# One metaformer block: spectral attention, Fourier mixer, layer norms, sigmoid recurrence

A Trainium2 kernel in raw Bass, and a series of changes to it. Each change is traced through the code, then its result is given.

The kernel runs one program per engine in a single block, and semaphores that each engine waits on order the accesses to the shared SBUF tensors and the eight banks of `PS`. The attention part builds scores, probabilities and a mixing matrix `cft` from small matmuls and transposes, many of them in bank 6 of `PS`. The first mixer stage walks 32 groups of four columns of `x_t`: each group is copied into one of the `MIX_RING` = 5 slots of `x_mix` by gpsimd (even groups), the vector engine (groups 1, 5, 9, ...) or the scalar engine (groups 3, 7, 11, ...). The tensor engine multiplies each slot by `acft` into banks 4 to 7 and raises `mix_filled`; the scalar engine drains each bank into `a0`, and `mix_filled` also frees ring slots. Later loops apply the Gelu stage and the second layer norm, and a chunked sigmoid recurrence over `y_s` alternates tensor, vector and scalar engines.

## The inputs

The reference program's inputs, by name, type and shape:

~~~text
x: float32 [4, 32, 128, 128]
L0_conv_key_w: float32 [1, 16, 16, 9, 2]
L0_conv_key_skip_w: float32 [1, 16]
L0_conv_key_skip_b: float32 [16]
L0_conv_query_w: float32 [1, 16, 16, 9, 2]
L0_conv_query_skip_w: float32 [1, 16]
L0_conv_query_skip_b: float32 [16]
L0_conv_value_w: float32 [1, 16, 16, 9, 2]
L0_conv_value_skip_w: float32 [1, 16]
L0_conv_value_skip_b: float32 [16]
L0_conv_proj_w: float32 [16, 1, 32, 17, 2]
L0_conv_proj_skip_w: float32 [16, 1]
L0_conv_proj_skip_b: float32 [1]
L0_conv_norm1_g: float32 [1]
L0_conv_norm1_b: float32 [1]
L0_conv_attn_norm_g: float32 [1]
L0_conv_attn_norm_b: float32 [1]
L0_conv_norm2_g: float32 [1]
L0_conv_norm2_b: float32 [1]
L0_conv_mixer_w1: float32 [1, 1, 32, 17, 2]
L0_conv_mixer_skip_w1: float32 [1, 1]
L0_conv_mixer_skip_b1: float32 [1]
L0_conv_mixer_norm_g1: float32 [1]
L0_conv_mixer_norm_b1: float32 [1]
L0_conv_mixer_w2: float32 [1, 1, 32, 17, 2]
L0_conv_mixer_skip_w2: float32 [1, 1]
L0_conv_mixer_skip_b2: float32 [1]
L0_conv_mixer_norm_g2: float32 [1]
L0_conv_mixer_norm_b2: float32 [1]
L0_conv_mixer_out_g: float32 [1]
L0_conv_mixer_out_b: float32 [1]
L0_ffn_W: float32 [128, 128]
L0_ffn_V: float32 [128, 128]
L0_ffn_gamma: float32 [128]
L0_ffn_beta: float32 [128]
~~~

## The kernel

This version passes the check below. Parts that the changes do not touch are left out, as marked.

~~~python
from contextlib import ExitStack
import numpy as np
import concourse.bass as bass
from concourse import mybir
F32 = mybir.dt.float32
I32 = mybir.dt.int32
ALU = mybir.AluOpType
ACT = mybir.ActivationFunctionType
AX = mybir.AxisListType
NT, H, W = 128, 128, 128
NB, TB = 4, 32
NH, HG = 16, 4
MH, MW = 32, 16
MODES = MW * 2 * MH
LH, LW = 16, 8
NF = 65
PIX = H * W
LN_C_EPS, EPS = 1e-6, 1e-5
XC = 8
XR = H // XC
LN_POOL = 9
G4 = NT // 4
# ... lines 23 to 27 left out
MIX_RING = 5
MIX_ACT = 4
LAG_LN, LAG_TR, LAG_MV, LAG_W, LAG_WX, LAG_BN = 6, 7, 8, 9, 10, 12
STEPS, BURN = 16, 8
GUESS = 0.5
Q = H // STEPS
CHUNKS = TB * Q
GR = NB
TOL = 1e-5
FUNCS = [("c", 0), ("c", 32)] + [("c", k) for k in range(1, 32)] + [("s", k) for k in range(1, 33)]
ROWS = [("c", k) for k in range(33)] + [("s", k) for k in range(1, 33)]
SCALARS = ["norm1_g", "attn_norm_g", "attn_norm_b", "norm2_g", "norm2_b", "mixer_norm_g1",
           "mixer_norm_b1", "mixer_norm_g2", "mixer_out_g", "mixer_out_b", "mixer_skip_w1",
           "mixer_skip_b1", "mixer_skip_w2"]
ROW_AT = {n: (i, 1) for i, n in enumerate(SCALARS)}
for _i, _n in enumerate(["query_skip_w", "key_skip_w", "value_skip_w", "proj_skip_w"]):
    ROW_AT[_n] = (len(SCALARS) + NH * _i, NH)
ROW_W = len(SCALARS) + 4 * NH
ROW_AT["mixer_w1"] = (ROW_W, MH * 17 * 2)
ROW_AT["mixer_w2"] = (ROW_W + MH * 17 * 2, MH * 17 * 2)
ROW_N = ROW_W + 2 * MH * 17 * 2
def constants():
    n = np.arange(128)
    def func(f, k):
        a = 2 * np.pi * n * k / 128
        return np.cos(a) if f == "c" else np.sin(a)
    half = np.array([2 ** -0.5 if f == "c" and k in (0, 32) else 1 for f, k in FUNCS])
    basis = np.stack([func(f, k) * (2 ** -0.5 if (f, k) == ("c", 0) else 1) for f, k in ROWS], 1) / 128
    gram = np.stack([func(f, k) for f, k in FUNCS[:64]], 1) / 128 * half[:64] * 16
    edge = np.zeros((128, 2, 64))
    for i, (f, k) in enumerate(FUNCS[:64]):
        edge[:, 0, i] = func(f, k) * half[i]
        edge[:, 1, i] = {"c": 1, "s": -1}[f] * func("s" if f == "c" else "c", k) * half[i]
    edge = edge.reshape(128, 128) / 128 * (8 * 2 ** 0.5)
    h = np.concatenate([np.arange(16), np.arange(-16, 0)])
# ... lines 63 to 94 left out
CONST, CONST_AT = constants()
def metaformer(nc, t, out):
# ... lines 97 to 100 left out
    with ctx:
        def sb(name, shape, dt=F32):
            return ctx.enter_context(nc.sbuf_tensor(name, shape, dt))
        def sem(name):
            return ctx.enter_context(nc.semaphore(name))
        PS = ctx.enter_context(nc.psum_tensor("PS", [128, 8, 512], F32))
        CST = sb("CST", [128, CONST.shape[1]])
        def const(name):
            a, n = CONST_AT[name]
            return CST[:, a:a + n]
# ... lines 111 to 113 left out
        def const_on(name, n):
            a = CONST_AT[name][0]
            return CST[:, a:a + n]
# ... lines 117 to 121 left out
        SML = sb("SML", [128, 2624])
        FLAG = sb("FLAG", [1, 1], I32)
        def flat(a):
            n = 1
            for k in a.shape:
                n *= k
            names = "abcde"[:len(a.shape)]
            v = a.rearrange(" ".join(names) + " -> (" + " ".join(names) + ")") if len(names) > 1 else a
            return v.unsqueeze(0)
        x_t = BIG1[:, :].rearrange("t (h w) -> t h w", w=W)
# ... lines 132 to 159 left out
        PRM = BIG3[:, 12544:12544 + ROW_N]
        gf = BIG3[:, 12416:12544]
        t0 = BIG3[:, 14800:15824]
        prob_t = BIG3[:, 15824:16336].rearrange("p (g t) -> p g t", g=4)
# ... lines 164 to 177 left out
        PROD_AT = [(BIG2, 8192), (BIG2, 9728), (BIG3, 10336), (BIG3, 2144),
                   (BIG2, 6144), (BIG2, 11264), (BIG2, 12800), (BIG2, 14336)]
        def prod(n):
            tile, a = PROD_AT[n % 8]
            return tile[:, a:a + 1536].rearrange("p (w k h) -> p w k h", k=3, h=MH)
        x_mix = BIG3[:, 5632:5632 + 512 * MIX_RING].rearrange("t (k w h) -> t k w h", k=MIX_RING, h=H)
        zt = BIG3[0:64, 0:4096].rearrange("k (t p) -> k t p", p=32)
        ta1 = BIG3[:, 4096:8192].rearrange("k (g n) -> k g n", n=H)
# ... lines 186 to 199 left out
        def wx(g):
            v = BIG3[:, :].rearrange("d (b h t) -> d b h t", b=NB, t=TB)
            return v[:, 4 * g // TB, :, 4 * g % TB:4 * g % TB + 4]
# ... lines 203 to 223 left out
        def s(name):
            if name not in scn:
                scn[name] = len(scn)
                assert len(scn) <= 54
            return sc[:, scn[name]:scn[name] + 1]
        def prm(name):
            a, n = ROW_AT[name]
            return PRM[:, a:a + n]
        def modes(a):
            return a.rearrange("t (w v h) -> t w v h", v=2, h=MH)
        z3_1 = BIG3[:, 4096:5632].rearrange("t (w k h) -> t w k h", k=3, h=MH)
        z3_2 = BIG3[:, 9216:10752].rearrange("t (w k h) -> t w k h", k=3, h=MH)
        wy_rows = nc.dram_tensor("wy_rows", [NH, 3 * MW * MH], F32).ap()
        xn_tok = nc.dram_tensor("xn_rows", [NT, H, W], F32).ap()
        xn_row = xn_tok.rearrange("t h w -> h t w")
        sems = {}
        def S(name):
            if name not in sems:
                sems[name] = sem(name)
            return sems[name]
        def bank(k):
            return PS[:, k, :]
# ... lines 246 to 252 left out
        def four(x, n):
            u, j = n // 2, n % 2
            return x[:, 8 * u:8 * u + 8, :].rearrange("h (a j t) w -> h a j (t w)", a=2, j=2)[:, :, j, :]
        def four_at(n):
            t = 8 * (n // 2) + 2 * (n % 2)
            return [t, t + 1, t + 4, t + 5]
        def columns(g):
            return x_t[:, :, 4 * g:4 * g + 4].rearrange("t h w -> t w h")
        def halves(k):
            return bank(k).rearrange("h (a x) -> h a x", a=2)
        def emptied(e, name, n):
            if (n + 1) // 2:
                e.wait_ge(S(name + "_act"), (n + 1) // 2)
            if n // 2:
                e.wait_ge(S(name + "_dve"), n // 2)
        def empty(e, name, n0, n1, move):
            act = e is scalar_engine
            for n in range(n0, n1):
                if (n % 2 == 0) == act:
                    e.wait_ge(S(name + "_filled"), n + 1)
                    move(e, n).then_inc(S(name + ("_act" if act else "_dve")), 1)
        def copy(e, o, i):
            return e.activation(o, i, ACT.Copy) if e is scalar_engine else e.tensor_copy(o, i)
        def move_rs(e, n):
            k = P1_N[n]
            return copy(e, rs[:, :, P1_T * n:P1_T * n + k],
                        PS[:, n % 4, 0:NF * k].rearrange("w (t f) -> w f t", f=NF))
        def mode_parts():
            v = PS[:, 4:6, :].rearrange("t a (k s v w) -> t s w v (a k)", k=8, s=2, v=2)
            yield slice(0, 16), v[:, 0]
            yield slice(31, 16, -1), v[:, 1, :, :, 1:16]
            yield slice(16, 17), v[:, 1, :, :, 0:1]
        def move_rx(e, n):
            return copy(e, rx[:, 4 * n:4 * n + 4, :].rearrange("f j t -> f (j t)"), bank(n % 4))
        def move_zt(base):
            return lambda e, n: copy(e, zt[:, :, 4 * n:4 * n + 4],
                                     PS[0:64, base + n % 4, :].rearrange("k (p t) -> k t p", p=4))
        def move_ta(ta, base):
            return lambda e, n: copy(e, ta[:, 4 * n:4 * n + 4, :].rearrange("k g n -> k (g n)"),
                                     bank(base + n % 4))
        def move_p2(e, n):
            k = P2_N[n]
            return copy(e, p2[:, :, P2_T * n:P2_T * n + k],
                        PS[:, 6 + n % 2, 0:33 * k].rearrange("w (t f) -> w f t", f=33))
        def move_lnw(e, n):
            return copy(e, ln_w[:, n % 2].rearrange("w (h t) -> w t h", t=4),
                        bank(n % 2).rearrange("w (t h) -> w t h", t=4))
        def at(states, g, j):
            return states[:, :, bass.ds(j, 1), TB * g:TB * g + TB]
        def start(g):
            return start_a[:, :, TB * g:TB * g + TB].unsqueeze(2)
        def sums(g, dj):
            return PS[:, g + GR * dj, 0:Q * TB].rearrange("d (q j t) -> d q j t", q=Q, t=TB)
        def unrolled(n, turn):
            for i in range(1, n):
                turn(i)
        def recur(e, sweep, starts=None, judge=None):
            def looped(n, turn):
                with e.Fori(1, n) as i:
                    turn(i)
# ... lines 313 to 328 left out
        scalar_engine = nc.scalar
        small = ctx.enter_context(nc.allow_non_contiguous_dma("weights' columns"))
        block = ctx.enter_context(nc.Block())
        @block.sync
        def _(sp):
            n = CONST_AT["edge"][0]
            sp.dma_start(CST[:, 0:n], t["const"][:, 0:n]).then_inc(S("basis_in"), 16)
            for c in range(XC):
                tokens = slice(XR * c, XR * c + XR)
                sp.dma_start(x_h[:, tokens, :], x_row[:, tokens, :]).then_inc(S(f"x_in{c}"), 16)
# ... lines 339 to 349 left out
            sp.dma_start(s("beta"), t["beta"].unsqueeze(1)).then_inc(S("w_in"), 16)
            for c in range(XC):
                sp.wait_ge(S("ln_act"), c + 1)
                sp.wait_ge(S("ln_pool"), c + 1)
# ... lines 354 to 372 left out
            sp.wait_ge(S("s_filled"), 1)
            for c in range(XC):
                sp.wait_ge(S(f"xn_out{c}"), 16)
            for c in range(XC):
                rows = slice(XR * c, XR * c + XR)
                sp.dma_start(x_t[:, rows, :], xn_tok[:, rows, :]).then_inc(S("xt_in"), 16)
            sp.wait_ge(S("ma"), 1)
            for g in range(G4):
# ... lines 381 to 389 left out
        SMALL_IN = 10
        @block.gpsimd
        def _(pool):
            seq = [0]
            def link(ins):
                seq[0] += 1
                ins.then_inc(S("pool_seq"), 1)
                pool.wait_ge(S("pool_seq"), seq[0])
            for c in range(XC):
                if c == XC - 2:
                    pool.wait_ge(S("w_in"), 16 * SMALL_IN)
                    for k, (wt, part) in enumerate(((w_qry, 0), (w_qry, 1), (w_key, 0), (w_key, 1))):
# ... lines 402 to 407 left out
                last.then_inc(S("ln_pool"), 1)
            pool.memset(gf, 0.0).then_inc(S("gf_zero"), 1)
            wv, ps = wcp[:, 1952:1953], wcp[:, 1953:1954]
            lows = [slice(0, 8), slice(24, 32)]
            def b(part, lo=None, w=MW):
                v = w_proj[:, :, 1:1 + w, part] if lo is None else w_proj[:, lo, 1:1 + w, part]
                return v.rearrange("n h w -> n w h")
            def a(part, k):
                return w_val[:, 8 * k:8 * k + 8, 1:9, part].rearrange("n h w -> n w h")
            for part in range(2):
                link(pool.tensor_scalar(wy[:, :, 1 + part, :], b(part), wv, None, ALU.mult))
            for k, lo in enumerate(lows):
                tk = wtmp[:, 0:LW, 8 * k:8 * k + 8]
                for part, (p, q, op) in ((0, (0, 0, ALU.add)), (0, (1, 1, ALU.subtract)),
                                      (1, (0, 1, ALU.add)), (1, (1, 0, ALU.add))):
                    o = wy[:, 0:LW, 1 + part, lo]
                    link(pool.tensor_tensor(tk, b(p, lo, LW), a(q, k), ALU.mult))
                    link(pool.tensor_tensor(o, o, tk, op))
                for part in range(2):
                    o = wy[:, 0:LW, 1 + part, lo]
                    link(pool.tensor_scalar(tk, a(part, k), ps, None, ALU.mult))
                    pool.tensor_tensor(o, o, tk, ALU.add).then_inc(S("wy"), 1)
                    pool.wait_ge(S("wy"), 2 * k + part + 1)
            wy_re, wy_im = wy[:, :, 1, :], wy[:, :, 2, :]
            link(pool.tensor_tensor(wy[:, :, 0, :], wy_re, wy_im, ALU.add))
            pool.tensor_scalar(wy[:, :, 0, :], wy[:, :, 0, :], -1.0, None, ALU.mult).then_inc(S("wy3"), 1)
            pool.tensor_tensor(wy_im, wy_im, wy_re, ALU.subtract).then_inc(S("wy3"), 1)
            pool.wait_ge(S("prod"), NH)
            pool.wait_ge(S("xt_in"), 16 * XC)
            for g in range(32):
                if g % 2 == 0:
                    if g >= MIX_RING:
                        pool.wait_ge(S("mix_filled"), g + 1 - MIX_RING)
                    pool.tensor_copy(x_mix[:, g % MIX_RING], columns(g)).then_inc(S("x_mix_pool"), 1)
            pool.wait_ge(S("kap"), 1)
            pool.wait_ge(S("a0"), 32)
            pool.wait_ge(S("mix_filled"), 32)
            for g in range(G4):
                v = slice(4 * g, 4 * g + 4)
                pool.tensor_tensor(m1[:, v, :], a0[:, v, :], kap[:, v].unsqueeze(2).to_broadcast([128, 4, W]),
                                   ALU.mult).then_inc(S("ka0"), 1)
            pool.wait_ge(S("ka0"), 32)
            for g in range(G4):
                pool.wait_ge(S(f"stage_in{g % 3}"), 16 * (g // 3 + 1))
                v = a0[:, 4 * g:4 * g + 4, :]
                pool.tensor_tensor(v, v, stage[:, g % 3, :, :], ALU.add).then_inc(S("xa"), 1)
            pool.wait_ge(S("xa"), G4)
            pool.wait_ge(S("bet"), 1)
            for i in range(G4 + 1):
                if i >= 7 and i % 4 == 3:
                    pool.wait_ge(S("ln2_coef"), (i - 3) // 4)
                if i < G4:
                    v = slice(4 * i, 4 * i + 4)
                    pool.tensor_tensor(m1[:, v, :], m1[:, v, :], bet[:, v].unsqueeze(2).to_broadcast([128, 4, W]),
                                       ALU.mult).then_inc(S("bm1"), 1)
                if i:
                    v = slice(4 * i - 4, 4 * i)
                    pool.wait_ge(S("bm1"), i)
                    pool.tensor_tensor(a0[:, v, :], a0[:, v, :], m1[:, v, :], ALU.add).then_inc(S("xm"), 1)
# ... lines 467 to 474 left out
        def _(pe):
            def mm(o, l, rhs, start=True, stop=True, **k):
                return pe.matmul(o, l, rhs, start=start, stop=stop, **k)
            def tr(o, i):
                n = i.partition_size() if callable(i.partition_size) else i.partition_size
                return pe.matmul(o, i, ident[0:n, 0:n], is_transpose=True, start=True, stop=True)
            def gram(b, q0, q1):
                tb = slice(TB * b, TB * b + TB)
                for q in range(q0, q1):
                    for j in range(4):
                        v = x_h[:, tb, 4 * q + j]
                        last = mm(PS[TB * j:TB * j + TB, 7, tb], v, v, q == 0, q == W // 4 - 1, skip_group_check=True)
                if q1 == W // 4:
                    last.then_inc(S("gram"), 1)
            pe.wait_ge(S("basis_in"), 16)
            for c in range(XC):
                pe.wait_ge(S("ln_act"), c + 1)
                pe.wait_ge(S("ln_pool"), c + 1)
# ... lines 493 to 499 left out
                if c >= 2:
                    gram((c - 2) // 2, 16 * (c % 2), 16 * (c % 2) + 16)
                if c == XC - 2:
                    pe.wait_ge(S("w_in"), 16 * SMALL_IN)
                    pe.wait_ge(S("qk_c"), 1)
# ... lines 505 to 530 left out
            def low_gram(j0, j1):
                for j in range(j0, j1):
                    f = rx[0:64 if j == 0 else 128, j, :]
                    mm(PS[:, 7, 128:256], f, f, j == 0, False)
            low_gram(0, 14)
# ... lines 536 to 547 left out
                for b in range(NB):
                    tb = slice(TB * b, TB * b + TB)
                    last = mm(PS[tb, 5, :], xlow_t[:, part, tb], u[:, :, tb], n == 0, n == 3,
                              skip_group_check=True)
            last.then_inc(S("s_filled"), 1)
            def attend(hg):
                pe.wait_ge(S("prod"), HG * (hg + 1))
                for a in range(2):
                    for k in range(2):
                        for b in range(NB):
                            tb = slice(TB * b, TB * b + TB)
                            v = prod(4 * hg + b)[:, 8 * k:8 * k + 8]
                            rhs = v[:, :, 0::2, :] if a else v[:, :, 1:2, :].to_broadcast([128, 8, 2, MH])
                            last = mm(PS[tb, 2 + k, :], prob_t[:, hg, tb], rhs, hg == 0 and a == 0,
                                      hg == 3 and a == 1, skip_group_check=True)
                return last
            gram(3, 0, 32)
            pe.wait_ge(S("prob"), 1)
            for k in range(4):
                last = tr(PS[:, 4, 128 * k:128 * k + 128], prob[:, 4 * k:4 * k + 4, :])
            last.then_inc(S("pt_filled"), 1)
            pe.wait_ge(S("prob_t"), 1)
            pe.wait_ge(S("gx"), 1)
            for b in range(NB):
                tb = slice(TB * b, TB * b + TB)
                last = mm(PS[tb, 6, 256:288], fold, gx[:, tb])
            last.then_inc(S("gf_filled"), 1)
            attend(0).then_inc(S("prod_used"), 1)
            pe.wait_ge(S("gf"), 1)
            pe.wait_ge(S("cbd"), 1)
            tr(PS[:, 6, 0:128], cbd).then_inc(S("c_filled"), 1)
            attend(1).then_inc(S("prod_used"), 1)
            pe.wait_ge(S("cft"), 1)
            tr(PS[:, 6, 128:256], cft)
            mm(PS[:, 6, 256:384], cft, gf).then_inc(S("k1_filled"), 1)
            for k in range(2):
                last = mm(bank(k), cft, t0[:, 512 * k:512 * k + 512])
            last.then_inc(S("cx_filled"), 1)
            attend(2).then_inc(S("prod_used"), 1)
            attend(3)
            mm(PS[0:1, 6, 0:1], ones[0:1, 0:1], ones[0:1, 0:1]).then_inc(S("y_filled"), 1)
            pe.wait_ge(S("dg"), 1)
            mm(PS[:, 6, 384:512], ones, dg).then_inc(S("bc_filled"), 1)
            def transposes(i, z3, n, zb):
                if n % 4 == 0:
                    pe.wait_ge(S(f"z3_{i}"), n // 4 + 1)
                for p in range(4 * n, 4 * n + 4):
                    part, w = p // 16, p % 16
                    last = tr(PS[0:64, zb + n % 4, 128 * (p % 4):128 * (p % 4) + 128], z3[:, w, 1 - part:3 - part, :])
                last.then_inc(S(f"zt{i}_filled"), 1)
            def rows(i, ta, tb):
                for n in range(8):
                    if n >= 4:
                        emptied(pe, f"ta{i}", n - 3)
                    for g in range(4 * n, 4 * n + 4):
                        last = mm(PS[:, tb + n % 4, 128 * (g % 4):128 * (g % 4) + 128],
                                  zt[:, 4 * g:4 * g + 4, :], fr[0:64, :])
                    last.then_inc(S(f"ta{i}_filled"), 1)
            pe.wait_ge(S("acft"), 1)
            for g in range(32):
                if g >= 4:
                    pe.wait_ge(S("a0"), g - 3)
                if g % 2 == 0:
                    pe.wait_ge(S("x_mix_pool"), g // 2 + 1)
                else:
                    pe.wait_ge(S("x_mix_act" if g % 4 == 3 else "x_mix_dve"), g // 4 + 1)
                for w in range(4):
                    last = mm(PS[:, 4 + g % 4, 128 * w:128 * w + 128], x_mix[:, g % MIX_RING, w, :], acft)
                last.then_inc(S("mix_filled"), 1)
                if g == 3:
                    pe.wait_ge(S("kap_dg"), 1)
                    mm(PS[:, 3, 0:128], ones, dg).then_inc(S("kap_filled"), 1)
                if g >= 24:
                    n = g - 24
                    if n == 0:
                        pe.wait_ge(S("kap"), 1)
                    if n >= 4:
                        pe.wait_ge(S("zt1"), n - 3)
                    transposes(1, z3_1, n, 0)
            pe.wait_ge(S("zt1"), 8)
            rows(1, ta1, 0)
            emptied(pe, "ta1", 8)
            pe.wait_ge(S("a0"), 32)
            def pair(u, ta, banks, filled):
                for a in range(2):
                    for j in range(2):
                        rows = slice(64 * j, 64 * j + 64)
                        last = mm(PS[:, banks[j], 256 * a:256 * a + 256], ta[rows, 2 * u + a, :],
                                  block_w[rows, 256 * j:256 * j + 256])
                        if a:
                            last.then_inc(S(filled), 1)
            for turn in range(0, G4 + LAG_P2, 4):
                for u in range(turn // 2, min(turn // 2 + 2, G4 // 2)):
                    if u >= 3:
# ... lines 642 to 655 left out
            for k, (bk, a) in X1_AT.items():
                n = 68 if 0 < k < 16 else 34
                o, fn = PS[:, bk, a:a + n], p2[:, k, :]
                cos = col_modes[:, 0:34].unsqueeze(1).to_broadcast([128, n // 34, 34])
                last = mm(o, fn, cos, True, k == 0)
                if k:
                    sin = col_modes[:, 34:102] if k < 16 else col_modes[:, 68:102]
                    last = mm(o, p2[:, 16 + k, :], sin, False, True)
                if k in (7, 14, 16):
# ... lines 665 to 668 left out
            def skip_factors(n):
                if n == 4:
                    pe.wait_ge(S("dg2"), 1)
                    mm(PS[:, 3, 128:256], ones, dg)
                    pe.wait_ge(S("z0"), 1)
                    tr(PS[0:64, 3, 256:384], z0).then_inc(S("z0t_filled"), 1)
                if n == 7:
                    pe.wait_ge(S("z0t"), 1)
                    mm(PS[:, 3, 384:512], fr[0:64, :], z0t).then_inc(S("g0_filled"), 1)
# ... lines 678 to 709 left out
            def sweep(n, k0, j0, turns):
                for dj in range(0 if j0 == 0 else 1, 2):
                    for g in range(GR):
                        if dj:
                            pe.wait_ge(S("state"), GR * k0 + g + 1)
                        else:
                            pe.wait_ge(S("start"), n * GR + (g + 1))
                        mm(sums(g, dj), v_t, at(y_s, g, j0) if dj else start(g)).then_inc(S("vy"), 1)
                def turn(i):
                    for dj in range(2):
                        for g in range(GR):
                            pe.wait_ge(S("state"), i * (2 * GR) + (GR * (k0 + dj) + g + 1 - GR))
                            mm(sums(g, dj), v_t, at(y_s, g, i * 2 + (j0 + dj - 1))).then_inc(S("vy"), 1)
                turns((STEPS - j0) // 2, turn)
            def judge(p):
                pe.wait_ge(S("gap"), 1)
                tr(PS[0:1, 0, 0:128], s("gap")).then_inc(S("gap_filled"), 1)
# ... lines 727 to 735 left out
        def _(act):
            def load_table(function):
                act.activation(sc[0:1, 59:60], ident[0:1, 0:1], function)
            roots = [0]
            def root(o, i):
                roots[0] += 1
                act.wait_ge(S("root_of"), roots[0])
                act.activation(o, i, ACT.Sqrt).then_inc(S("root"), 1)
            def spectra(c):
                for n in range(len(P1_N)):
                    if (P1_T * n + P1_N[n] - 1) // XR == c:
                        act.wait_ge(S("rs_filled"), n + 1)
                        move_rs(act, n).then_inc(S("rs"), 1)
            for c in range(XC):
                root(ln_r[:, XR * c:XR * c + XR], ln_tmp[:, c % 2, :])
                act.wait_ge(S("ln_coef"), c + 1)
# ... lines 752 to 760 left out
            act.activation(v_t, PS[:, 5, 128:256], ACT.Copy).then_inc(S("wt"), 1)
            spectra(XC - 1)
            root(s("s1"), s("rt"))
            for c in (4, 5):
# ... lines 765 to 791 left out
            for b in range(NB):
                tb = slice(TB * b, TB * b + TB)
                last = act.activation(gf[tb, tb], PS[tb, 6, 256:288], ACT.Copy)
            last.then_inc(S("gf"), 1)
            load_table(ACT.Sqrt)
            act.wait_ge(S("cx_filled"), 1)
# ... lines 798 to 801 left out
            act.activation(ztmp, ma, ACT.Square, accum_out=s("p_ma")).then_inc(S("p_ma"), 1)
            def mix_columns(g):
                act.activation(x_mix[:, g % MIX_RING], columns(g), ACT.Copy).then_inc(S("x_mix_act"), 1)
            act.wait_ge(S("xt_in"), 16 * XC)
            mix_columns(MIX_ACT - 1)
            root(s("al"), s("rt"))
            root(s("rm"), s("rt"))
            for g in range(32):
# ... lines 810 to 812 left out
                if g == 14:
                    root(s("r1"), s("rt"))
                act.wait_ge(S("mix_filled"), g + 1)
                act.activation(a0[:, :, 4 * g:4 * g + 4],
                               PS[:, 4 + g % 4, :].rearrange("h (w t) -> h t w", w=4), ACT.Copy).then_inc(S("a0"), 1)
                if g % MIX_ACT == MIX_ACT - 1 and g + MIX_ACT < 32:
                    mix_columns(g + MIX_ACT)
            load_table(ACT.Gelu)
            empty(act, "ta1", 0, 8, move_ta(ta1, 0))
# ... lines 822 to 841 left out
            for i in range(G4 + LAG_WX):
                if i % 4 == 1 and 0 <= i // 4 - 1 < XC:
                    c = i // 4 - 1
                    root(ln_r[:, XR * c:XR * c + XR], ln_tmp[:, c % 2, :])
# ... lines 846 to 866 left out
            def sweep(n, k0, j0, turns):
                for dj in range(2):
                    for g in range(GR):
                        if j0 and dj == 0:
                            act.activation(at(y_s, g, j0), wx_step[:, g, :, j0:j0 + 1, :], ACT.Sigmoid,
                                           scale=s("bs"), bias=s("bb_guess")).then_inc(S("state"), 1)
                        else:
                            act.wait_ge(S("vy_wx"), GR * (k0 + dj - 1) + g + 1)
                            act.activation(at(y_s, g, j0 + dj), sums(g, dj), ACT.Sigmoid,
                                           bias=s("bb")).then_inc(S("state"), 1)
                def turn(i):
                    for dj in range(2):
                        for g in range(GR):
                            act.wait_ge(S("vy_wx"), i * (2 * GR) + (GR * (k0 + dj - 1) + g + 1))
                            act.activation(at(y_s, g, i * 2 + (j0 + dj)), sums(g, dj),
                                           ACT.Sigmoid, bias=s("bb")).then_inc(S("state"), 1)
# ... lines 883 to 885 left out
        def _(dve):
            seq = [0]
            def link(ins):
                seq[0] += 1
                ins.then_inc(S("dve_seq"), 1)
                dve.wait_ge(S("dve_seq"), seq[0])
            TT, TS, STT = dve.tensor_tensor, dve.tensor_scalar, dve.scalar_tensor_tensor
            roots = [0]
            def ask_root(i, eps):
                TS(s("rt"), i, eps, None, ALU.add).then_inc(S("root_of"), 1)
            def inv_root(o, i, eps, times=None):
                ask_root(i, eps)
                take_root(o, times)
            def take_root(o, times=None):
                roots[0] += 1
                dve.wait_ge(S("root"), roots[0])
                link(dve.reciprocal(o, o))
                if times is not None:
                    link(TT(o, o, times, ALU.mult))
            def ln_rows(c, src, rows):
                for row in rows:
                    last = dve.bn_stats(ln_st[:, c % 2, row, :], src[:, XR * c + row, :])
                return last
            def ln_moments(c, src, rows, eps, keep):
# ... lines 910 to 916 left out
                link(STT(dd, d, 0.25, d, ALU.mult, ALU.mult))
                keep = keep[:, XR * c:XR * c + XR] if keep is not None else d
                link(TT(keep, dd, v, ALU.add))
                TS(ln_tmp[:, c % 2, :], keep, eps, None, ALU.add).then_inc(S("root_of"), 1)
            def ln_coefs(c, done):
                roots[0] += 1
                dve.wait_ge(S("root"), roots[0])
                rs, b = ln_r[:, XR * c:XR * c + XR], ln_b[:, XR * c:XR * c + XR]
                link(dve.reciprocal(rs, rs))
                STT(b, ln_tmp[:, 2 + c % 2, :], -0.5, rs, ALU.mult, ALU.mult).then_inc(S(done), 1)
                dve.wait_ge(S(done), c + 1)
            dve.wait_ge(S("x_in0"), 16)
            ln_moments(0, x_h, range(XR), LN_C_EPS, row_var)
            for c in range(XC):
                if c + 1 < XC:
                    dve.wait_ge(S(f"x_in{c + 1}"), 16)
                    ln_moments(c + 1, x_h, range(XR), LN_C_EPS, row_var)
# ... lines 934 to 962 left out
                for k, lo in enumerate((slice(0, 8), slice(24, 32))):
                    last = dve.tensor_copy(xlow[:, part, :, 8 * k:8 * k + 8], ts[:, 0:LW, 2 - 2 * part, lo])
            last.then_inc(S("xlow"), 1)
            TT(ts[:, :, 1, :], ts[:, :, 0, :], ts[:, :, 2, :], ALU.add).then_inc(S("ts"), 1)
            dve.wait_ge(S("xlow_filled"), 1)
            dve.tensor_copy(xlow_t.rearrange("m v t -> m (v t)"), PS[:, 6, 0:256]).then_inc(S("m_low"), 1)
            dve.wait_ge(S("m_low"), 1)
            mb = mqk[:, 0, :].unsqueeze(2).to_broadcast([128, NH, NT])
            xb = [xlow_t[:, k, :].unsqueeze(1).to_broadcast([128, NH, NT]) for k in range(2)]
            TT(u_rr, mb, xb[0], ALU.mult).then_inc(S("u_dve"), 1)
            TT(u_ri, mb, xb[1], ALU.mult).then_inc(S("u_dve"), 1)
            mb = mqk[:, 1, :].unsqueeze(2).to_broadcast([128, NH, NT])
            TT(u_ir, mb, xb[0], ALU.mult).then_inc(S("u_dve"), 1)
            dve.wait_ge(S("g_filled"), 1)
            TS(g_s, PS[:, 7, 128:128 + NT], s("s1"), None, ALU.mult).then_inc(S("g_s"), 1)
            dve.wait_ge(S("g_t_filled"), 1)
            dve.memset(cbd, 0.0)
            for b in range(NB):
                tb = slice(TB * b, TB * b + TB)
                last = TS(g_c[tb, :], PS[tb, 6, 384 + TB * b:384 + TB * b + TB], sc[tb, scn["s1"]:scn["s1"] + 1],
                          None, ALU.mult)
            link(last)
            link(TT(stmp, wqk.unsqueeze(2).to_broadcast([128, NH, TB]),
                    g_c.unsqueeze(1).to_broadcast([128, NH, TB]), ALU.mult))
            dve.wait_ge(S("s_filled"), 1)
            link(TT(scr, stmp, PS[:, 5, :].rearrange("t (n s) -> t n s", s=TB), ALU.add))
            link(dve.tensor_reduce(smax, scr, AX.X, ALU.max))
            TT(scr, scr, smax.unsqueeze(2).to_broadcast([128, NH, TB]), ALU.subtract).then_inc(S("s_shift"), 1)
            def mix_columns(*groups):
                for g in groups:
                    if g >= MIX_RING:
                        dve.wait_ge(S("mix_filled"), g + 1 - MIX_RING)
                    dve.tensor_copy(x_mix[:, g % MIX_RING], columns(g)).then_inc(S("x_mix_dve"), 1)
            def products(hg, b0=0, b1=NB):
                if hg >= 2:
                    dve.wait_ge(S("prod_used"), hg - 1)
                for b in range(b0, b1):
                    TT(prod(4 * hg + b), xrep[:, b], wr[:, hg], ALU.mult).then_inc(S("prod"), 1)
            dve.wait_ge(S("rep"), 16 * 32)
            products(0, 0, 1)
            dve.wait_ge(S("s_exp"), 1)
            link(dve.tensor_reduce(ssum, prob, AX.X, ALU.add))
            link(dve.reciprocal(ssum, ssum))
            TT(prob, prob, ssum.unsqueeze(2).to_broadcast([128, NH, TB]), ALU.mult).then_inc(S("prob"), 1)
            dve.wait_ge(S("prob"), 1)
            products(0, 1)
            link(TT(stmp, prob, pswv.unsqueeze(2).to_broadcast([128, NH, TB]), ALU.mult))
            link(dve.tensor_reduce(c32, stmp.rearrange("t n s -> t s n"), AX.X, ALU.add))
            for b in range(NB):
                tb = slice(TB * b, TB * b + TB)
                last = dve.tensor_copy(cbd[tb, tb], c32[tb, :])
            last.then_inc(S("cbd"), 1)
            for c in (3, 6, 7):
                dve.wait_ge(S(f"xn_out{c}"), 16)
            dve.wait_ge(S("gram"), 4)
            products(1)
            dve.wait_ge(S("c_filled"), 1)
            STT(cft, PS[:, 6, 0:NT], s("s1"), ident, ALU.mult, ALU.add).then_inc(S("cft"), 1)
            dve.wait_ge(S("k1_filled"), 1)
            link(dve.tensor_copy(cf, PS[:, 6, 128:256]))
            link(TT(k1x, PS[:, 6, 256:384], cf, ALU.mult))
            link(dve.tensor_reduce(s("q"), k1x, AX.X, ALU.add))
            link(TS(s("q"), s("q"), 1.0 / PIX, None, ALU.mult))
            products(2)
            products(3)
            dve.wait_ge(S("p_cx"), 1)
            link(STT(s("q"), s("p_cx"), -2.0, s("q"), ALU.mult, ALU.add))
            dve.wait_ge(S("y_filled"), 1)
            TT(ma, cx, y_ps, ALU.add).then_inc(S("ma"), 1)
            link(dve.tensor_copy(y_m, y_ps))
            dve.wait_ge(S("ma"), 1)
            dve.wait_ge(S("xt_in"), 16 * XC)
            mix_columns(1)
            dve.wait_ge(S("p_ma"), 1)
            link(STT(s("va"), s("p_ma"), 2.0, s("q"), ALU.mult, ALU.add))
            inv_root(s("al"), s("va"), EPS, prm("attn_norm_g"))
            TS(dg, ident, s("al"), None, ALU.mult).then_inc(S("dg"), 1)
            link(TT(s("x0"), s("al"), s("al"), ALU.mult))
            link(TT(s("x0"), s("x0"), s("va"), ALU.mult))
            dve.wait_ge(S("bc_filled"), 1)
            TT(acft, cft, PS[:, 6, 384:512], ALU.mult).then_inc(S("acft"), 1)
            inv_root(s("rm"), s("x0"), EPS, prm("norm2_g"))
            link(TT(s("kappa"), s("rm"), prm("mixer_skip_w1"), ALU.mult))
            TS(dg, ident, s("kappa"), None, ALU.mult).then_inc(S("kap_dg"), 1)
            TT(s("sm"), s("rm"), s("al"), ALU.mult)
            w1 = prm("mixer_w1").rearrange("t (h w v) -> t v w h", v=2, w=17)[:, :, 1:17, :]
            mam, zwm, ztm, ym = modes(ma), modes(zw), modes(ztmp), modes(y_m)
            TT(zwm[:, :, 0, :], mam[:, :, 0, :], w1[:, 0], ALU.mult)
            TT(zwm[:, :, 1, :], mam[:, :, 0, :], w1[:, 1], ALU.mult)
            TT(ztm[:, :, 0, :], mam[:, :, 1, :], w1[:, 1], ALU.mult)
            link(TT(ztm[:, :, 1, :], mam[:, :, 1, :], w1[:, 0], ALU.mult))
            TT(zwm[:, :, 0, :], zwm[:, :, 0, :], ztm[:, :, 0, :], ALU.subtract)
            TT(zwm[:, :, 1, :], zwm[:, :, 1, :], ztm[:, :, 1, :], ALU.add).then_inc(S("zw"), 1)
            dve.wait_ge(S("zw"), 1)
            link(TS(y_m, y_m, s("al"), None, ALU.mult))
            mix_columns(5)
            dve.wait_ge(S("kap_filled"), 1)
            dve.tensor_copy(kap, PS[:, 3, 0:NT]).then_inc(S("kap"), 1)
            link(TT(s("x0"), s("sm"), s("sm"), ALU.mult))
            mix_columns(9, 13)
            dve.wait_ge(S("p_z1"), 1)
            link(STT(s("x0"), s("p_z1"), 2.0, s("x0"), ALU.mult, ALU.mult))
            inv_root(s("r1"), s("x0"), EPS, prm("mixer_norm_g1"))
            link(TT(s("f1"), s("r1"), s("sm"), ALU.mult))
            link(TS(ztmp, y_m, s("kappa"), None, ALU.mult))
            o = z3_1.rearrange("t w k h -> t w (k h)")[:, :, MH:3 * MH]
            STT(o, zw.rearrange("t (w k) -> t w k", w=MW), s("f1"),
                ztmp.rearrange("t (w k) -> t w k", w=MW), ALU.mult, ALU.add).then_inc(S("z3_1"), 1)
            dve.wait_ge(S("z3_1"), 1)
            TS(z3_1[:, :, 0, :], z3_1[:, :, 2, :], -1.0, None, ALU.mult).then_inc(S("z3_1"), 1)
            mix_columns(17, 21, 25, 29)
            link(TT(s("cu"), prm("mixer_skip_w1"), prm("norm2_b"), ALU.mult))
            link(TT(s("cu"), s("cu"), prm("mixer_norm_b1"), ALU.add))
            link(TT(s("cu"), s("cu"), prm("mixer_skip_b1"), ALU.add))
            for n in range(8):
                dve.wait_ge(S("zt1_filled"), n + 1)
                move_zt(0)(dve, n).then_inc(S("zt1"), 1)
            empty(dve, "ta1", 0, 8, move_ta(ta1, 0))
            for i in range(G4 + 3):
                if i < G4:
                    dve.wait_ge(S("ka0"), 2 * (i // 2) + 2)
                    dve.wait_ge(S("b1_filled"), i + 1)
                    v = four(m1, i)
                    TT(v, halves(i % 6), v, ALU.add).then_inc(S("u_sum"), 1)
                if 0 <= i - 3 < G4:
                    dve.wait_ge(S("m1"), i - 2)
                    for n in four_at(i - 3):
                        last = dve.bn_stats(st2[:, n, :], m1[:, n, :])
            link(last)
            TT(kap, st2[:, :, 1], st2[:, :, 1], ALU.mult)
            TT(bet, st2[:, :, 4], st2[:, :, 4], ALU.mult)
            link(TT(dg, st2[:, :, 2], st2[:, :, 5], ALU.add))
            link(TT(kap, kap, bet, ALU.add))
            STT(dg, kap, float(W // 2), dg, ALU.mult, ALU.add).then_inc(S("rowsq"), 1)
            for bk, k0, n in ((0, 1, 7), (1, 8, 7), (2, 15, 1)):
                dve.wait_ge(S("x1_filled"), bk + 1)
                v = PS[:, bk, 0:68 * n].rearrange("t (k s w) -> t s k w", s=2, w=34)
                dve.tensor_copy(x1m[:, k0:k0 + n].rearrange("t h v w -> t h (v w)"), v[:, 0])
                dve.tensor_copy(x1m[:, 32 - k0:32 - k0 - n:-1].rearrange("t h v w -> t h (v w)"), v[:, 1])
# ... lines 1102 to 1160 left out
            for i in range(G4 + LAG_BN):
                g = i - 1
                if 0 <= g < G4:
# ... lines 1164 to 1168 left out
                    if g % 4 == 3:
                        ln_moments(g // 4, a0, four_at(g % 4), EPS, None)
                    else:
                        ln_rows(g // 4, a0, four_at(g % 4))
                g = i - LAG_LN
# ... lines 1174 to 1178 left out
                if g >= 0:
                    dve.wait_ge(S("wx"), g + 1)
                    dve.bn_stats(bn_st[:, g, :], wx(g)).then_inc(S("bn"), 1)
                if i % 4 == 1 and 0 <= i // 4 - 1 < XC:
                    ln_coefs(i // 4 - 1, "ln2_coef")
            dve.memset(start_a, 0.0).then_inc(S("start"), GR)
# ... lines 1185 to 1193 left out
            def add_z(b, dj, j):
                STT(sums(b, dj), wx_step[:, b, :, bass.ds(j, 1), :], s("bs"), sums(b, dj),
                    ALU.mult, ALU.add).then_inc(S("vy_wx"), 1)
            def sweep(n, k0, j0, turns):
                for dj in range(0 if j0 == 0 else 1, 2):
                    for g in range(GR):
                        dve.wait_ge(S("vy"), GR * (k0 + dj - 1) + g + 1)
                        add_z(g, dj, j0 + dj)
                def turn(i):
                    for dj in range(2):
                        for g in range(GR):
                            dve.wait_ge(S("vy"), i * (2 * GR) + (GR * (k0 + dj - 1) + g + 1))
                            add_z(g, dj, i * 2 + (j0 + dj))
                turns((STEPS - j0) // 2, turn)
            def starts(k):
                for g in range(GR):
                    dve.wait_ge(S("state"), k * GR + (g + 1 - GR))
                    a, b = TB * g, TB * g + TB
                    last = y_s[:, :, STEPS - 1, a:b]
                    dve.tensor_copy(start_a[:, 1:Q, a:b], last[:, 0:Q - 1, :])
                    dve.tensor_copy(start_a[:, 0, a + 1:b], last[:, Q - 1, 0:TB - 1]).then_inc(S("start"), 1)
# ... lines 1215 to 1236 left out
_NAMES = ["x", "L0_conv_key_w", "L0_conv_key_skip_w", "L0_conv_query_w", "L0_conv_query_skip_w",
# ... lines 1238 to 1243 left out
def kernel(**inputs):
# ... lines 1245 to 1248 left out
    for name in _NAMES + ["const"]:
        a = np.ascontiguousarray(CONST if name == "const" else inputs[name])
        arrays[f"in_{name}"] = a
        tensors[name.replace("L0_conv_", "").replace("L0_ffn_", "")] = nc.dram_tensor(
            f"in_{name}", a.shape, mybir.dt.from_np(a.dtype), kind="ExternalInput").ap()
    out = nc.dram_tensor("out_x", inputs["x"].shape, F32, kind="ExternalOutput").ap()
# ... lines 1255 to 1258 left out
~~~

## The check

Each version is built for the chip and then run in the instruction-level simulator with its race detector on. The run must end, and the outputs must be finite and agree with the reference within bounds. A version can fail by a data race (a PSUM bank conflict among them), a semaphore race, a deadlock, NaN or inf, wrong values, a read of memory that it has not written, or a refusal by the build. The simulator fills memory that was never written with NaN and refuses most reads of bytes that still belong to an earlier tile.

## Change 1, to the kernel above

~~~diff
--- before.py
+++ after.py
@@ -435,7 +435,7 @@
             pool.wait_ge(S("prod"), NH)
             pool.wait_ge(S("xt_in"), 16 * XC)
             for g in range(32):
-                if g % 2 == 0:
+                if g % MIX_ACT != MIX_ACT - 1:
                     if g >= MIX_RING:
                         pool.wait_ge(S("mix_filled"), g + 1 - MIX_RING)
                     pool.tensor_copy(x_mix[:, g % MIX_RING], columns(g)).then_inc(S("x_mix_pool"), 1)
@@ -607,10 +607,10 @@
             for g in range(32):
                 if g >= 4:
                     pe.wait_ge(S("a0"), g - 3)
-                if g % 2 == 0:
-                    pe.wait_ge(S("x_mix_pool"), g // 2 + 1)
+                if g % MIX_ACT == MIX_ACT - 1:
+                    pe.wait_ge(S("x_mix_act"), (g + 1) // MIX_ACT)
                 else:
-                    pe.wait_ge(S("x_mix_act" if g % 4 == 3 else "x_mix_dve"), g // 4 + 1)
+                    pe.wait_ge(S("x_mix_pool"), g + 1 - (g + 1) // MIX_ACT)
                 for w in range(4):
                     last = mm(PS[:, 4 + g % 4, 128 * w:128 * w + 128], x_mix[:, g % MIX_RING, w, :], acft)
                 last.then_inc(S("mix_filled"), 1)
@@ -1031,8 +1031,6 @@
             TT(ma, cx, y_ps, ALU.add).then_inc(S("ma"), 1)
             link(dve.tensor_copy(y_m, y_ps))
             dve.wait_ge(S("ma"), 1)
-            dve.wait_ge(S("xt_in"), 16 * XC)
-            mix_columns(1)
             dve.wait_ge(S("p_ma"), 1)
             link(STT(s("va"), s("p_ma"), 2.0, s("q"), ALU.mult, ALU.add))
             inv_root(s("al"), s("va"), EPS, prm("attn_norm_g"))
@@ -1055,11 +1053,9 @@
             TT(zwm[:, :, 1, :], zwm[:, :, 1, :], ztm[:, :, 1, :], ALU.add).then_inc(S("zw"), 1)
             dve.wait_ge(S("zw"), 1)
             link(TS(y_m, y_m, s("al"), None, ALU.mult))
-            mix_columns(5)
             dve.wait_ge(S("kap_filled"), 1)
             dve.tensor_copy(kap, PS[:, 3, 0:NT]).then_inc(S("kap"), 1)
             link(TT(s("x0"), s("sm"), s("sm"), ALU.mult))
-            mix_columns(9, 13)
             dve.wait_ge(S("p_z1"), 1)
             link(STT(s("x0"), s("p_z1"), 2.0, s("x0"), ALU.mult, ALU.mult))
             inv_root(s("r1"), s("x0"), EPS, prm("mixer_norm_g1"))
@@ -1070,7 +1066,6 @@
                 ztmp.rearrange("t (w k) -> t w k", w=MW), ALU.mult, ALU.add).then_inc(S("z3_1"), 1)
             dve.wait_ge(S("z3_1"), 1)
             TS(z3_1[:, :, 0, :], z3_1[:, :, 2, :], -1.0, None, ALU.mult).then_inc(S("z3_1"), 1)
-            mix_columns(17, 21, 25, 29)
             link(TT(s("cu"), prm("mixer_skip_w1"), prm("norm2_b"), ALU.mult))
             link(TT(s("cu"), s("cu"), prm("mixer_norm_b1"), ALU.add))
             link(TT(s("cu"), s("cu"), prm("mixer_skip_b1"), ALU.add))
~~~

The change gives every column group except each fourth one to gpsimd, removes the vector engine's x_mix copies and its wait on xt_in, and renumbers the tensor engine's waits. Two things are to be checked: whether each x_mix_pool threshold is reached exactly when the group's ring slot has been written, and whether the vector engine's later accesses stay ordered without its xt_in wait.

The gpsimd loop copies groups with `g % MIX_ACT != MIX_ACT - 1` in ascending order, one `x_mix_pool` increment each. Up to and including such a group there are `g + 1 - (g + 1) // MIX_ACT` of them: 1, 2, 3 for groups 0 to 2, 4 for group 4, 24 for group 30. The Trainium skill, "GPSIMD Engine Reference", states that each core starts an instruction after finishing its share of the one before, so the n-th increment covers the n-th copy. Groups 3, 7, ..., 31 are the scalar engine's, counted 1 to 8. Before reuse, gpsimd waits for `mix_filled` at `g + 1 - MIX_RING`, so group g - 5 has been read; the scalar engine copies g + 4 after `g + 1`, which covers group g - 1 in that slot.

The vector engine's `xt_in` wait stood before copies reading `columns(g)`, a view of `x_t`; those copies are gone. Its later loop over `four(m1, i)` waits for `ka0`, which gpsimd raises after its own `xt_in` wait and `mix_filled` at 32. Its `ta1` copies, which overlap `x_mix` in `BIG3`, wait for `ta1_filled`, which the tensor engine raises behind all 32 groups' matmuls. That order holds.

Verdict: it passes the check.

Result: the version passed the check.

## Change 2, on top of change 1

This one passes the check and is taken as given; a later change starts from it.

~~~diff
--- before.py
+++ after.py
@@ -988,11 +988,6 @@
             link(TT(scr, stmp, PS[:, 5, :].rearrange("t (n s) -> t n s", s=TB), ALU.add))
             link(dve.tensor_reduce(smax, scr, AX.X, ALU.max))
             TT(scr, scr, smax.unsqueeze(2).to_broadcast([128, NH, TB]), ALU.subtract).then_inc(S("s_shift"), 1)
-            def mix_columns(*groups):
-                for g in groups:
-                    if g >= MIX_RING:
-                        dve.wait_ge(S("mix_filled"), g + 1 - MIX_RING)
-                    dve.tensor_copy(x_mix[:, g % MIX_RING], columns(g)).then_inc(S("x_mix_dve"), 1)
             def products(hg, b0=0, b1=NB):
                 if hg >= 2:
                     dve.wait_ge(S("prod_used"), hg - 1)
~~~

## Change 3, to the kernel above

~~~diff
--- before.py
+++ after.py
@@ -1059,7 +1059,7 @@
             dve.wait_ge(S("kap_filled"), 1)
             dve.tensor_copy(kap, PS[:, 3, 0:NT]).then_inc(S("kap"), 1)
             link(TT(s("x0"), s("sm"), s("sm"), ALU.mult))
-            mix_columns(9, 13)
+            mix_columns(9)
             dve.wait_ge(S("p_z1"), 1)
             link(STT(s("x0"), s("p_z1"), 2.0, s("x0"), ALU.mult, ALU.mult))
             inv_root(s("r1"), s("x0"), EPS, prm("mixer_norm_g1"))
~~~

The change drops group 13 from the vector engine's mix_columns(9, 13) call, leaving group 9 alone there. Two things are to be checked: whether x_mix_dve still reaches every count the tensor engine waits for up to group 29, and whether x_mix[:, 13 % MIX_RING] holds group 13's columns when its matmuls read it.

For groups with `g % 4 == 1` the tensor engine waits for `x_mix_dve` at `g // 4 + 1`: 1, 2, 3, 4 for groups 1, 5, 9, 13, and 8 for group 29. The vector engine now copies 1, 5, 9, 17, 21, 25 and 29, seven increments. Three of them precede the `p_z1` wait; the fourth is group 17's, in the call after `inv_root(s("r1"), s("x0"), EPS, prm("mixer_norm_g1"))`.

`inv_root` waits for `root`, which the scalar engine raises in `root(s("r1"), s("rt"))` at `g == 14`. To get there it must pass `act.wait_ge(S("mix_filled"), g + 1)` for `g` = 13, a count of 14. The tensor engine gives the fourteenth increment after group 13's matmuls, which wait for `x_mix_dve` at 4 while it stands at 3. Tensor waits on vector, vector on scalar, scalar on tensor: deadlock.

Slot 13 % 5 = 3 also still holds group 8, and group 29's count of 8 is out of reach, but the queue stops at group 13 before either matters.

Verdict: it deadlocks.

Result: the version deadlocked.

~~~text
DeadlockException: Deadlock detected!
simulate(): machine quiescent with 52 timeline(s) still parked — deadlock:
  core 0 I-1674: parked on DeviceAcquire { device: Engine { engine: PE, component: WAIT_STAGE }, role: OTHER, parts: DeviceParts { mask: 65535, mode: 0 } }
  core 0 I-1674: parked on SemWait { wait: SyncWait { sync_type: semaphore, id: 191, ant_name: Some("x_mix_dve"), wait_mode: sem_ge_imm, wait_value: Some(4), wait_reg: None }, receive_overhead_ns: 29 }
  core 0 I-1675: parked on DeviceAcquire { device: Engine { engine: PE, component: WAIT_STAGE }, role: OTHER, parts: DeviceParts { mask: 65535, mode: 0 } }
  core 0 I-1676: parked on DeviceAcquire { device: Engine { engine: PE, component: WAIT_STAGE }, role: OTHER, parts: DeviceParts { mask: 65535, mode: 0 } }
[cut]
~~~

## Change 4, to the kernel above

~~~diff
--- before.py
+++ after.py
@@ -1070,7 +1070,7 @@
                 ztmp.rearrange("t (w k) -> t w k", w=MW), ALU.mult, ALU.add).then_inc(S("z3_1"), 1)
             dve.wait_ge(S("z3_1"), 1)
             TS(z3_1[:, :, 0, :], z3_1[:, :, 2, :], -1.0, None, ALU.mult).then_inc(S("z3_1"), 1)
-            mix_columns(17, 21, 25, 29)
+            mix_columns(13, 17, 21, 25, 29)
             link(TT(s("cu"), prm("mixer_skip_w1"), prm("norm2_b"), ALU.mult))
             link(TT(s("cu"), s("cu"), prm("mixer_norm_b1"), ALU.add))
             link(TT(s("cu"), s("cu"), prm("mixer_skip_b1"), ALU.add))
~~~

The change adds group 13 to the vector engine's later mix_columns call, ahead of group 17. Two things are to be checked: whether the scalar engine can reach root(s("r1")) at g == 14 before group 13 is copied, and whether the mix_filled wait for group 13 still protects its x_mix slot.

The line `mix_columns(9, 13)` is untouched by the diff, so the vector engine copies group 13 there and a second time ahead of group 17. The first copy brings `x_mix_dve` to 4, group 13's matmuls run, `mix_filled` reaches 14, and the scalar engine gets to `root(s("r1"), s("rt"))` at `g == 14`. That place holds.

The second copy writes slot 13 % 5 = 3 behind the wait for `mix_filled` at 13 + 1 - 5 = 9, which covers groups only up to 8, the slot's user before 13. By then the vector engine has passed the `r1` root, so it is ordered behind group 13's matmuls, `mix_filled` at 14. Gpsimd's copy of group 18 goes to 18 % 5 = 3 after exactly that count. Nothing orders these two writes of slot 3: a data race, and group 18's matmuls can read group 13's columns.

The extra increment also makes `x_mix_dve` 5, group 17's threshold, before group 17 is copied. That release needs the second copy complete, so the conflict over slot 3 comes first.

Verdict: it fails with a data race.

Result: the version failed with a data race.

~~~text
RaceCondition: Single-core race (core 0)
WRITE(BIG3) without proper synchronization with prior op WRITE(BIG3) which is Pool instruction #121, but this WRITE is only synchronized with Pool instructions through #118.
Prior Instruction I-463 :  PL TensorCopy wait:S[mix_filled]>=14 out=[dt.float32@BIG3_set+7168:[[16384, 128], [1, 512]]] in=[dt.float32@BIG1_set+72:[[16384, 128], [1, 4], [128, 128]]]  update:S[x_mix_pool]++1
Current Instruction I-4657 : DVE TensorCopy wait:S[mix_filled]>=9 out=[dt.float32@BIG3_set+7168:[[16384, 128], [1, 512]]] in=[dt.float32@BIG1_set+52:[[16384, 128], [1, 4], [128, 128]]]  update:S[x_mix_dve]++1
~~~

## Change 5, on top of change 2

~~~diff
--- before.py
+++ after.py
@@ -435,7 +435,7 @@
             pool.wait_ge(S("prod"), NH)
             pool.wait_ge(S("xt_in"), 16 * XC)
             for g in range(32):
-                if g % MIX_ACT != MIX_ACT - 1:
+                if g % 2 == 0:
                     if g >= MIX_RING:
                         pool.wait_ge(S("mix_filled"), g + 1 - MIX_RING)
                     pool.tensor_copy(x_mix[:, g % MIX_RING], columns(g)).then_inc(S("x_mix_pool"), 1)
~~~

The change restricts gpsimd's x_mix copies to even column groups again, leaving the other engines' programs as they are. Two things are to be checked: whether x_mix_pool reaches every count g + 1 - (g + 1) // MIX_ACT that the tensor engine waits for, and whether every group's columns are written into its x_mix slot by some engine before the matmuls read it.

Gpsimd copies groups 0, 2, 4, ..., 30 and raises `x_mix_pool` 16 times. The tensor engine waits on that semaphore for every group except each fourth: 4, 5, 6 for groups 4, 5, 6, then 7 for group 8, 8 for group 9, up to 24 for group 30. Gpsimd's copy of g waits for `mix_filled` at `g + 1 - MIX_RING`: 8 for group 12 and 10 for group 14.

At group 8 `mix_filled` is 8, the copies of 0 to 12 complete, the count is 7 and the group runs. At group 9 `mix_filled` is 9. The tensor engine needs an eighth increment, which is group 14's copy; that copy needs `mix_filled` at 10, which only group 9's matmuls give. Each waits for the other, and the scalar engine stands at `mix_filled` 10 as well: deadlock.

The second place fails too: groups 1 and 5 have no writer, and their matmuls read slots 1 and 0 without those columns. Such values would spoil the outputs, but the run stops before the outputs are checked.

Verdict: it deadlocks.

Result: the version deadlocked.

~~~text
DeadlockException: Deadlock detected!
simulate(): machine quiescent with 51 timeline(s) still parked — deadlock:
  core 0 I-1650: parked on DeviceAcquire { device: Engine { engine: PE, component: WAIT_STAGE }, role: OTHER, parts: DeviceParts { mask: 65535, mode: 0 } }
  core 0 I-1650: parked on SemWait { wait: SyncWait { sync_type: semaphore, id: 144, ant_name: Some("x_mix_pool"), wait_mode: sem_ge_imm, wait_value: Some(8), wait_reg: None }, receive_overhead_ns: 29 }
  core 0 I-1651: parked on DeviceAcquire { device: Engine { engine: PE, component: WAIT_STAGE }, role: OTHER, parts: DeviceParts { mask: 65535, mode: 0 } }
  core 0 I-1652: parked on DeviceAcquire { device: Engine { engine: PE, component: WAIT_STAGE }, role: OTHER, parts: DeviceParts { mask: 65535, mode: 0 } }
[cut]
~~~
